# A change to a kernel

A Trainium2 kernel in raw Bass. Each change is traced through the code before it is run; then its result is given, and at the end why.

## The inputs

From the reference program:

~~~python
kernel_name = 'mk_seq_preln_d2_jaxref_r8_7530a3'
~~~

The reference program's inputs, by name, type and shape:

~~~text
L0_attn_h: float32 [4, 1024, 128]
L0_attn_Wqvk: float32 [128, 384]
L0_attn_Wo: float32 [128, 128]
L0_ffn_router_w: float32 [128, 8]
L0_ffn_gate_proj: float32 [8, 128, 352]
L0_ffn_up_proj: float32 [8, 128, 352]
L0_ffn_down_proj: float32 [8, 352, 128]
L1_attn_w_q: float32 [128, 128]
L1_attn_w_k: float32 [128, 32]
L1_attn_w_v: float32 [128, 32]
L1_attn_w_o: float32 [128, 128]
L1_attn_g: float32 [128]
L1_ffn_W1: float32 [128, 512]
L1_ffn_b1: float32 [512]
L1_ffn_quantum_phases: float32 [512]
L1_ffn_quantum_weights_real: float32 [512]
L1_ffn_quantum_weights_imag: float32 [512]
L1_ffn_W2: float32 [512, 128]
L1_ffn_b2: float32 [128]
~~~

## The kernel

This version passes the check below. Parts that the changes do not touch are left out, as marked.

~~~python
from contextlib import ExitStack
import numpy as np
import concourse.bass as bass
from concourse import mybir
F32 = mybir.dt.float32
I32 = mybir.dt.int32
BF16 = mybir.dt.bfloat16
ALU = mybir.AluOpType
ACT = mybir.ActivationFunctionType
AX = mybir.AxisListType.X
P = 128
B, S, D = 4, 1024, 128
H, HD, KV = 16, 8, 4
T = B * S // P
GT = 4
NG = T // GT
GW = GT * P
# ... lines 18 to 30 left out
FC = F1 // P
LN_EPS = 1e-5
RMS_EPS = float(np.finfo(np.float32).eps)
SCALE = 1.0 / float(np.sqrt(D))
# ... lines 35 to 45 left out
ROUND = 12582912.0
PI_IN = 3.1415925
TWO_ONES = float(np.uint32(0x3F803F80).view(np.float32))
AT_ONE = 1
class Chain:
    def __init__(self, eng, sem, own_wait=False):
        self.eng, self.sem, self.start, self.n, self.own_wait = eng, sem, 0, 0, own_wait
    def done(self, ins):
        self.n += 1
        ins.then_inc(self.sem, 1)
        self.eng.wait_ge(self.sem, self.start + self.n)
        if self.own_wait:
            self.eng.nop(nofuse=True)
# ... lines 59 to 95 left out
        assert list(count.values()) == [32, 4 * self.G, self.G, 1, 1, 2, 2, 2]
        self.readers = {u: [(k, h) for v, k, h in borrowed if v == u] for u in range(33)}
        return out
ORDERS = [
    "bbbaabbabapababbabbbappabbababbabbabapbcabbabpbabababtppbnababbabbabbappababbababbabbpbmasbbbappcatn",
    "bbbbaabbpbabbabbbabbabpbabbabpbababbpbbaabbpbbababpbbababpbabbabpcbababpbabbabpbababbpabbbtpnmsbbbaabbpbabbapbbbaappactn",
# ... lines 102 to 108 stand in the diff
    for kind, offset in offsets:
        for u, start in starts.items():
            table.setdefault(start + offset, []).append((kind, u))
    return table
def at(window, event):
    return 8 * window + event
# ... lines 115 to 157 left out
def build(nc, h_in, Wqvk, Wo0, router_w, gate_proj, up_proj, down_proj, w_q, w_k, w_v, w_o, g_rms,
# ... lines 159 to 163 left out
    returned = nc.dram_tensor("returned", (2 * B * S, D), F32, kind="Internal").ap()
    x_dram = h_in.rearrange("b (t p) d -> p (b t) d", p=P)
    out_dram = out.rearrange("b (t p) d -> p (b t) d", p=P)
    with ExitStack() as ctx:
        def sb(name, shape, dt=F32):
            return ctx.enter_context(nc.sbuf_tensor(name, shape, dt))
        def sem(name):
            return ctx.enter_context(nc.semaphore(name))
        x = sb("x", [P, T, D])
        attn = sb("attn", [P, T, D])
# ... lines 174 to 198 left out
        act1 = spare[:, B * S:B * S + FC * GW].rearrange("p (c n) -> p c n", c=FC)
        spare_k = K[:, :, :, :].rearrange("p s j n -> p (s j n)").bitcast(F32)
        hid, arg, turns = (spare_k[:, n * FC * GW:(n + 1) * FC * GW].rearrange("p (c n) -> p c n", c=FC)
                           for n in range(3))
        ident = sb("ident", [P, P])
# ... lines 204 to 214 left out
        wo1 = sb("wo1", [P, D])
# ... lines 216 to 218 left out
        b1c = sb("b1c", [P, FC])
# ... lines 220 to 233 left out
        stats = sb("stats", [P, GT, 6])
        mv = sb("mv", [P, GT, 2])
        rstd = sb("rstd", [P, GT])
        rtmp = sb("rtmp", [P, GT])
        power = sb("power", [P, GT])
        tokens = sb("tokens", [P, GT, D])
        tokens2 = rows_flat[:, 0:GW].rearrange("p (t d) -> p t d", t=GT)
        hT = sb("hT", [P, GW])
        aT = sb("aT", [P, GW])
# ... lines 243 to 246 left out
        parts_ahead = attn[:, :, :].rearrange("p t d -> p (t d)")[:, 0:2 * SPL * GW].bitcast(BF16)\
# ... lines 248 to 292 left out
        tc1 = sb("tc1", [P, FC])
        tc2 = sb("tc2", [P, FC])
        thr = sb("thr", [P, FC])
        thc = sb("thc", [P, FC])
        sin_th = sb("sin_th", [P, FC])
        cos_th = sb("cos_th", [P, FC])
        coef = sb("coef", [P, FC])
        argb = sb("argb", [P, FC])
        y = rows_flat[:, 2 * GT * ROW:2 * GT * ROW + GW].rearrange("p (t d) -> p t d", t=GT)
        ps = ctx.enter_context(nc.psum_tensor("ps", [P, 8, 512], F32))
# ... lines 303 to 308 left out
            room = (wg, wu)[(k - PR[0]) // 4]
            return room[:, :, :].rearrange("p e f -> p (e f)")[:, (k % 4) * HALF:(k % 4 + 1) * HALF]
        def turn_bank(unit):
            return 2 * (unit % 2)
        PV_BANK, B_BANKS = 6, (4, 5, 7)
        x_in = [sem(f"x_in{b}") for b in range(B)]
# ... lines 315 to 320 stand in the diff
                 "negmax_ready", "negmaxT_psum", "negmaxT_ready", "negmax_rows", "scoresT", "exp_done", "pv_done",
                 "o_copied", "o_turned", "attn_done")
        from_one = ("rstd_ready", "qk_sb", "v_taken", "rest_done", "split_done", "o_copied", "o_turned",
                    "attn_done")
        s = [{n: sem(f"{n}{l}") for n in names} for l in range(2)]
        for l in range(2):
            s[l]["parts_written"] = [sem(f"parts_written{l}_{k}") for k in range((4, 2)[l])]
        loaded = [[sem(f"loaded{l}_{k}") for k in range(SLOTS)] for l in range(2)]
        pre = {n: sem("pre_" + n) for n in
               ("turned", "copied", "small", "small_read", "stats", "rstd", "normed", "exped", "picked", "indexed",
                "tables")}
        scattered = [[sem(f"scattered{v}_{choice}") for choice in range(2)] for v in range(GU)]
        ex = {n: sem("ex_" + n) for n in
              ("turned", "h_ready", "gate", "up", "silu", "mul", "act_turned", "act_ready", "down", "y_ready", "target", "padded")}
        tile_in = [sem(f"tile_in{k}") for k in range(TS)]
        tile_out = [sem(f"tile_out{k}") for k in range(YS)]
# ... lines 337 to 344 stand in the diff
            (wg[:, :, :], gate_proj.rearrange("e d f -> d e f")), (wu[:, :, :], up_proj.rearrange("e d f -> d e f")),
            *[(wd[0:w, c, :, :], down_proj[:, f:f + w, :].rearrange("e f d -> f e d")) for c, (f, w) in enumerate(FCH)],
            (wq1[:, :], w_q), (wk1[:, :], w_k), (wv1[:, :], w_v), (wo1[:, :], w_o), (gcol[:, :], g_rms),
            (w1[:, :], W1), (w2[:, :, :], W2.rearrange("(c p) d -> p c d", p=P)), (b1c[:, :], b1),
            (th[:, :], phases), (wrl[:, :], w_real), (wim[:, :], w_imag),
            (b2r[:, :], b2.rearrange("(a d) -> a d", a=1).broadcast_to([P, D])), (ropeT[:, :], rope),
        ]
        starting = [s[l][n] for l in range(2) for n in from_one] + \
            [ff[n] for n in ("arg", "y_ready", "a_turned", "stored")]
# ... lines 354 to 356 left out
        def apart(eng):
            eng.nop(nofuse=True)
# ... lines 359 to 361 left out
        def _(sp):
# ... lines 363 to 365 left out
            for semaphore in starting:
                sp.sem_inc(semaphore, 1)
            for dst, source in weights:
                sp.dma_start(dst, source).then_inc(w_in, 16)
            sp.sem_inc(ff["y_out"], FC)
            def load_tile(g, t):
                n = TILES * g + t
                k = n % TS
                if t == 0:
                    sp.wait_ge(pre["tables"], g + 1)
                    sp.wait_ge(s[0]["o_turned"], 2 * (NQ - 3) + AT_ONE)
# ... lines 377 to 379 left out
                if n >= TS:
                    sp.wait_ge(ex["turned"], n - TS + 1)
                    sp.wait_ge(ex["y_ready"], n - TS + 1)
                    sp.wait_ge(ex["target"], n - TS + 1)
                row = sp.value_load(row_of[0:1, g, t:t + 1], min_val=0, max_val=(E + 1) * CAP - P)
                sp.dma_start(x_tile[:, k, :], dispatch[g][bass.ds(row, P), :]).then_inc(tile_in[k], 16)
# ... lines 386 to 395 left out
            for l in range(2):
                sl = s[l]
                def load(b, q):
                    for a in range(SPL):
                        heads = q_parts[l][a, :, bass.ts(b, S)].rearrange("(h i) n -> i h n", i=HD)
                        heads = heads[:, 4 * q:4 * q + 4, :] if l == 0 else heads[:, q:H:KV, :]
                        for r in range(SPL):
                            row = (a * SPL + r) * HD
                            sp.dma_start(Q[row:row + HD, q, :, :], heads).then_inc(loaded[l][q], 16)
                            keys = k_parts[l][r, :, bass.ts(b, S)].rearrange("(h i) n -> i h n", i=HD)
# ... lines 406 to 408 left out
                    sp.dma_start(V[:, q, :, 0:w], v1[:, bass.ts(b, 8), w * q:w * q + w]).then_inc(loaded[l][q], 16)
# ... lines 410 to 414 left out
                sp.wait_ge(sl["v_taken"], 2 + AT_ONE)
# ... lines 416 to 419 left out
                sp.wait_ge(sl["v_taken"], NG + AT_ONE)
# ... lines 421 to 424 left out
                def batch(b, final):
                    for q in range(4):
                        g = 4 * b + q
                        if q == 0 or not final:
                            sp.wait_ge(sl["o_turned"], 2 * g + AT_ONE)
# ... lines 430 to 443 left out
            for u in range(NG):
                sp.wait_ge(ff["y_ready"], u + 1 + AT_ONE)
                sp.dma_start(out_dram[:, bass.ts(u, GT), :], y[:, :, :]).then_inc(ff["stored"], 16)
            sp.wait_ge(ff["stored"], 16 * NG + AT_ONE)
        @block.gpsimd
        def _(pool):
            own = Chain(pool, pool_own, own_wait=True)
            def inverse_of_batch(b):
# ... lines 452 to 456 left out
                pool.sem_inc(rstd_first if b == 0 else s[0]["rstd_ready"], 1)
            own.done(pool.memset(ones_rows(0, 2), TWO_ONES))
            pool.sem_inc(k_ones, 1)
# ... lines 460 to 485 left out
            pool.sem_inc(consts, 1)
            def inverse(ready, done, u, tmp=rtmp[:, :], var=mv[:, :, 1], to=rstd[:, :]):
                pool.wait_ge(ready, u + 1)
                apart(pool)
                own.done(pool.tensor_scalar(tmp, var, LN_EPS, 1.0, ALU.add, ALU.mult))
                pool.tensor_tensor(to, tmp, power[:, :], ALU.pow).then_inc(done, 1)
            def scatter_rows(u, n):
# ... lines 493 to 496 left out
                apart(pool)
                to = bass.IndirectOffsetOnAxis(ap=index[:, v, n // GT, n % GT:n % GT + 1], axis=0)
                pool.indirect_dma_start(dispatch[u // GU][:, :], to, rows[:, u % 2, n // GT, n % GT, :], None)\
                    .then_inc(scattered[v][n // GT], 16)
            def inverse_rows(u):
                inverse(pre["stats"], pre["rstd"], u, rtmp_r[:, u, :], mv_r[:, u, :, 1], rstd_r[:, u, :])
            def second_copy(u):
                pool.wait_ge(pre["normed"], u + 1)
                if u >= 2:
                    rows_sent(pool, u - 2, 1)
                apart(pool)
                own.done(pool.tensor_scalar(rows[:, u % 2, 1, :, 0:D], rows[:, u % 2, 0, :, 0:D], 1.0, 0.0, ALU.mult, ALU.add))
                for choice in range(2):
                    own.done(pool.iota(rows[:, u % 2, choice, :, D].bitcast(I32), pattern=[[2 * P, GT]],
# ... lines 511 to 517 left out
            def scatter_tile(n):
                k = n % YS
                pool.wait_ge(ex["y_ready"], n + 1)
                pool.wait_ge(ex["target"], n + 1)
                apart(pool)
                at = bass.IndirectOffsetOnAxis(ap=target[:, n % TS:n % TS + 1], axis=0)
                pool.indirect_dma_start(returned[:, :], at, y_tile[:, k, :], None,
                                        bounds_check=2 * B * S - 1, oob_is_err=False).then_inc(tile_out[k], 16)
            def inverse_rms(u):
                pool.wait_ge(s[1]["stats_ready"], u + 1)
                apart(pool)
                var = mv1[:, :, 1]
                own.done(pool.tensor_scalar(rtmp1[:, :], var, LN_EPS, 1.0, ALU.add, ALU.mult))
                own.done(pool.tensor_tensor(rms[:, :], rtmp1[:, :], power[:, :], ALU.pow))
                own.done(pool.tensor_tensor(rtmp1[:, :], var, rms[:, :], ALU.mult))
                own.done(pool.tensor_tensor(rtmp1[:, :], rtmp1[:, :], rms[:, :], ALU.mult))
                own.done(pool.tensor_scalar(rtmp1[:, :], rtmp1[:, :], RMS_EPS, 1.0, ALU.add, ALU.mult))
                own.done(pool.tensor_tensor(rtmp1[:, :], rtmp1[:, :], power[:, :], ALU.pow))
                own.done(pool.tensor_tensor(rstd_all[:, bass.ts(u, GT)], rms[:, :], rtmp1[:, :], ALU.mult))
                pool.sem_inc(s[1]["rstd_ready"], 1)
            def write_parts(l):
                sl = s[l]
                rows_k = P if l == 0 else KV * HD
                for v in range(NG // 2):
                    for half in range(2):
# ... lines 543 to 545 left out
                        if l == 0 and u in (0, 1, 3):
                            inverse_of_batch((1, 2, None, 3)[u])
                        written = sl["parts_written"][u % len(sl["parts_written"])]
                        pool.wait_ge(sl["split_done"], 2 * u + 2 + AT_ONE)
                        pool.dma_start(q_parts[l][:, :, bass.ts(u, GW)].rearrange("c p n -> p c n"),
                                       parts_of(l, u)[:, 0, :, :]).then_inc(written, 16)
                        pool.dma_start(k_parts[l][:, :, bass.ts(u, GW)].rearrange("c p n -> p c n"),
# ... lines 553 to 558 stand in the diff
                for c in range(fills):
                    pool.wait_ge(s[0]["attn_done"], (g * fills + c) * 7 // 8 + 1 + AT_ONE)
                    place_of = dispatch[g][c * FILL * P:(c + 1) * FILL * P, :].rearrange("(p r) w -> p (r w)", p=P)
                    pool.dma_start(place_of, some).then_inc(filled, 16)
            pool.wait_ge(filled, 16 * NGRP * fills)
            for kind, u in EARLY_ROWS:
                if kind == "RS":
# ... lines 566 to 571 left out
            pool.wait_ge(s[0]["o_turned"], 2 * (NQ - 2) + AT_ONE)
            apart(pool)
            own.done(pool.memset(acts[:, :, F0:F0P], 0.0))
            pool.sem_inc(ex["padded"], 1)
            for g in range(NGRP):
                for t in range(TILES):
                    if g == 0:
                        route(1, t)
                    elif t in TAKE:
                        inverse_rms(TAKE.index(t))
                    if g or t >= 2:
                        scatter_tile(TILES * g + t - 2)
# ... lines 584 to 604 stand in the diff
                        add_b2(u - 1)
            inverse(ff["stats"], ff["rstd"], 0)
            inverse(ff["stats"], ff["rstd"], 1)
            feed_forward(0, before=False)
            for v in range(NG - 3):
                feed_forward(v + 1)
            feed_forward(NG - 2, more=False)
            feed_forward(NG - 1, following=False, more=False)
            feed_forward(NG, now=False, following=False, more=False)
        @block.tensor
        def _(pe):
            def turn(src, bank, done):
                for k in range(GT):
                    last = pe.transpose(ps[:, bank, k * P:(k + 1) * P], src[:, k, :], ident[:, :])
                last.then_inc(done, 1)
            def project(l):
                sl = s[l]
                if l == 0:
                    wq, wv, wk = (wqvk[:, n * D:(n + 1) * D] for n in range(3))
                    rk, wd_v = P, D
# ... lines 625 to 627 left out
                def turned(u, half):
                    pe.wait_ge(sl["normed"], u + 1)
                    turn(tokens, 4 * half, sl["turned"])
                def projected(u, half):
                    h, bank = (hT, aT)[half], 4 * half
                    pe.wait_ge(sl["h_ready"], u + 1)
                    if not isinstance(u, int) or u >= 2:
                        pe.wait_ge(read, 2 * u - 2 + AT_ONE)
                        pe.wait_ge(sl["v_taken"], u - 1 + AT_ONE)
# ... lines 637 to 642 left out
                turned(0, 0)
                turned(1, 1)
                projected(0, 0)
                for half in range(2):
                    projected(half + 1, 1 - half)
                    turned(half + 2, half)
                for v in range(NG // 2 - 2):
                    for half in range(2):
                        projected(2 * v + half + 3, 1 - half)
                        turned(2 * v + half + 4, half)
                projected(NG - 1, 1)
                pe.wait_ge(read, 2 * NG - 2 + AT_ONE)
                pe.wait_ge(sl["v_taken"], NG - 1 + AT_ONE)
            def attention(l):
# ... lines 657 to 675 left out
                def borrowed(k, g):
                    for kind, h in hd.readers[k]:
                        if kind == "ON":
                            pe.wait_ge(sl["attn_done"], 2 * g + h + 1 + AT_ONE)
# ... lines 680 to 701 left out
                def pv(g, q, m):
                    h, t = hd.groups[m]
                    c = hd.cols(m)
                    if t == 0:
                        pe.wait_ge(sl["o_copied"], 2 * g + h + AT_ONE)
# ... lines 707 to 720 left out
                def out_turn(g, h, bank):
                    pe.wait_ge(sl["o_copied"], 2 * g + h + 1 + AT_ONE)
# ... lines 723 to 738 left out
                def batch(b, final):
                    for q in range(4):
# ... lines 741 to 743 left out
                        for ev in hd.events:
                            if ev[0] == "B":
                                pass_b(g, q, ev[1], ev[2])
                            elif ev[0] == "A":
                                k = ev[1]
                                if k == 0:
                                    for kind, h in hd.readers[32]:
                                        assert kind == "ON"
                                        pe.wait_ge(sl["attn_done"], 2 * g + h - 1 + AT_ONE)
# ... lines 753 to 770 left out
                            elif ev[0] == "MT" and more_1:
                                free(ev[2], g)
                                pe.wait_ge(sl["attn_done"], 2 * g + ev[3] + AT_ONE)
                                negmax_turn(g + 1, turn_bank(ev[2]))
                            elif ev[0] == "OT":
                                free(ev[2], g)
                                pe.wait_ge(sl["attn_done"], 2 * g + ev[1] + AT_ONE)
                                pe.wait_ge(sl["negmaxT_ready"], g + 1 + (ev[3] if more_1 else 0))
                                out_turn(g, ev[1], turn_bank(ev[2]))
                pe.wait_ge(sl["rest_done"] if l == 0 else sl["qk_sb"], 2 * NG + AT_ONE)
                pe.wait_ge(sl["v_taken"], NG + AT_ONE)
# ... lines 782 to 784 left out
                pe.wait_ge(sl["attn_done"], 2 * NQ + AT_ONE)
# ... lines 786 to 791 left out
            def route(g, step):
                first, second = ((1, 3), (6, 7))[g]
                for kind, u in ROUTE["tensor"][g].get(step, ()):
                    if kind in ("T1", "T2"):
                        pe.wait_ge(pre["copied"], TURNS[kind, u])
                        if kind == "T1":
                            pe.wait_ge(s[0]["attn_done"], 2 * 4 * (u // 2 + 1) + AT_ONE)
                            turn(attn[:, u * GT:(u + 1) * GT, :], first, pre["turned"])
                        else:
                            pe.wait_ge(pre["normed"], u + 1)
# ... lines 802 to 824 left out
                    else:
                        last = pe.matmul(ps[:, second, 0:E], ones[:, :], count[:, GU, :], start=True, stop=True)
                    last.then_inc(pre["small"], 1)
            def turn_tile(n):
                k = n % TS
                pe.wait_ge(tile_in[k], 16 * (n // TS + 1))
                if n >= 1:
                    pe.wait_ge(ex["h_ready"], n)
                if n >= 4:
                    pe.wait_ge(ex["y_ready"], n - 3)
                pe.transpose(ps[:, 5, 0:P], x_tile[:, k, 0:D], ident[:, :]).then_inc(ex["turned"], 1)
# ... lines 836 to 840 left out
            def gate_tile(n, expert):
                par = n % 2
                pe.wait_ge(ex["h_ready"], n + 1)
                if n >= 2:
                    pe.wait_ge(ex["silu"], n - 1)
                pe.matmul(ps[:, par, 0:F0], hT_tile[:, par, :], wg[:, bass.ds(expert, 1), :].rearrange("p a f -> p (a f)"),
                          start=True, stop=True).then_inc(ex["gate"], 1)
            def up_tile(n, expert):
# ... lines 849 to 851 left out
                pe.matmul(ps[:, 2 + par, 0:F0], hT_tile[:, par, :],
                          wu[:, bass.ds(expert, 1), :].rearrange("p a f -> p (a f)"),
                          start=True, stop=True).then_inc(ex["up"], 1)
            def turn_acts(n):
# ... lines 856 to 858 left out
                for c in range(len(FCH)):
                    last = pe.transpose(ps[:, 4, c * P:(c + 1) * P], acts[:, n % 2, c * P:(c + 1) * P], ident[:, :])
                last.then_inc(ex["act_turned"], 1)
            def down_tile(n, expert):
                pe.wait_ge(ex["act_ready"], n + 1)
                pe.wait_ge(ex["h_ready"], min(n + 4, NGRP * TILES))
                if n >= 1:
                    pe.wait_ge(ex["y_ready"], n)
                for c, (f, w) in enumerate(FCH):
                    last = pe.matmul(ps[:, 5, P:2 * P], actsT[0:w, n % 2, c, :],
                                     wd[0:w, c, bass.ds(expert, 1), :].rearrange("p a d -> p (a d)"),
# ... lines 870 to 888 left out
                        down_tile(n - 2, expert.pop(n - 2))
                    if n < TILES:
                        route(1, n)
                turn_acts(last - 1)
                down_tile(last - 2, expert[last - 2])
                down_tile(last - 1, expert[last - 1])
# ... lines 895 to 911 stand in the diff
                    turn(tokens2, third, ff["turned"])
            def ff_hidden(u, c):
# ... lines 914 to 920 stand in the diff
                pe.wait_ge(ff["relu"], FC * u + c + 1)
                if c == 0:
                    pe.wait_ge(ff["y_ready"], u + AT_ONE)
                for k in range(GT):
                    last = pe.matmul(ps[:, 6, k * D:(k + 1) * D], act1[:, c, k * P:(k + 1) * P], w2[:, c, :],
                                     start=(c == 0 and k == 0), stop=(c == FC - 1), skip_group_check=True)
                last.then_inc(ff["y_out"], 1)
            def feed_forward(u, before=True, now=True, following=True, more=True):
# ... lines 929 to 951 stand in the diff
            pe.wait_ge(consts, 5)
            pe.wait_ge(w_in, 16 * len(weights))
# ... lines 954 to 959 stand in the diff
                feed_forward(v + 1)
            feed_forward(NG - 2, more=False)
            feed_forward(NG - 1, following=False, more=False)
            feed_forward(NG, now=False, following=False, more=False)
        @block.scalar
        def _(act):
            act.dma_start(wqvk[:, :], Wqvk).then_inc(wqvk_in, 16)
            for l in range(2):
                act.sem_inc(s[l]["exp_done"], 3)
            def project(l):
# ... lines 970 to 972 left out
                def input_of(u, half):
                    h = (hT, aT)[half]
                    act.wait_ge(sl["turned"], u + 1)
                    if not isinstance(u, int) or u >= 2:
                        act.wait_ge(sl["v_out"], u - 1)
                    if l == 0:
                        act.activation(h[:, :], ps[:, 4 * half, :], ACT.Copy).then_inc(sl["h_ready"], 1)
                    else:
                        act.activation(h[:, :], ps[:, 4 * half, :], ACT.Copy, scale=gcol[:, 0:1])\
                            .then_inc(sl["h_ready"], 1)
                def body(v, half, more):
# ... lines 984 to 987 left out
                    for n in range(2):
# ... lines 989 to 992 left out
                        else:
                            act.wait_ge(sl["qk_sb"], 2 * u + n + 1 + AT_ONE)
                            src = qk32[0:r, n, :]
                        act.activation(parts_of(l, u)[0:r, n, 0, :], src, ACT.Copy).then_inc(sl["hi_done"], 1)
                    act.wait_ge(sl["v_out"], u + 1)
                    act.activation(v1[:, bass.ts(u, GT), 0:nh * (HD + 1)]
                                   .rearrange("p t (h i) -> p t h i", i=HD + 1)[:, :, :, 0:HD],
                                   ps[:, 4 * half + 3, 0:GT * nh * HD].rearrange("p (t h i) -> p t h i", t=GT, i=HD),
                                   ACT.Copy).then_inc(sl["v_taken"], 1)
                    for n in range(2):
                        r = rows[n]
                        act.wait_ge(sl["rest_done"], 2 * u + n + 1 + AT_ONE)
                        act.activation(parts_of(l, u)[0:r, n, 1, :], rest[0:r, n, :], ACT.Copy)\
                            .then_inc(sl["mid_done"], 1)
                    if more:
# ... lines 1008 to 1020 left out
            def attention(l):
                sl, hd = s[l], LAYERS[l]
                G, nB = hd.G, 4 * hd.G
                def negmax_copy(g, bank):
# ... lines 1025 to 1027 left out
                    act.activation(negmaxT[:, :], ps[0:SPL * 32, bank, 0:P // 2].bitcast(BF16),
                                   ACT.Copy).then_inc(sl["negmaxT_ready"], 1)
                negmax_copy(0, turn_bank(1))
                def batch(b, final):
                    for q in range(4):
                        g = 4 * b + q
                        for ev in hd.events:
                            if ev[0] == "B":
# ... lines 1036 to 1041 left out
                                act.activation(prob(l, 4 * m + j)[:, c:HALF], ps[:, B_BANKS[(4 * m + j) % 3], c:HALF],
                                               ACT.Exp, scale=SCALE).then_inc(sl["exp_done"], 1)
                            elif ev[0] == "OC":
                                act.wait_ge(sl["pv_done"], G * g + hd.last_of_half[ev[1]] + 3)
                                act.activation(oT[:, :], ps[:, PV_BANK, :], ACT.Copy)\
# ... lines 1047 to 1049 left out
                            elif ev[0] == "PV" and final and q == 3 and ev[1] in EARLY["scalar"][l]:
                                ff_prepare(*EARLY["scalar"][l][ev[1]], early=True)
# ... lines 1052 to 1056 left out
            def route(g, step):
                first = (1, 6)[g]
                for kind, u in ROUTE["scalar"][g].get(step, ()):
# ... lines 1060 to 1065 left out
                    act.wait_ge(pre["turned"], COPIES[kind, u] + 1)
                    if u >= 1:
                        before = {"CP1": "WO", "CP2": "LG"}[kind], u - 1
                        act.wait_ge(pre["small"], SMALL[before] + 1)
                    act.activation((aT if kind == "CP1" else hT)[:, :], ps[:, first, :], ACT.Copy)\
                        .then_inc(pre["copied"], 1)
            def take_tile(n):
                act.wait_ge(ex["turned"], n + 1)
                if n >= 2:
                    act.wait_ge(ex["up"], n - 1)
                act.activation(hT_tile[:, n % 2, :], ps[:, 5, 0:P], ACT.Copy)\
                    .then_inc(ex["h_ready"], 1)
# ... lines 1078 to 1082 left out
            def weigh_tile(n):
# ... lines 1084 to 1088 left out
                act.activation(y_tile[:, k, :], ps[:, 5, P:2 * P], ACT.Copy, scale=x_tile[:, n % TS, D + 1:D + 2])\
                    .then_inc(ex["y_ready"], 1)
            def experts():
                take_tile(0)
                for n in range(NGRP * TILES):
# ... lines 1094 to 1100 left out
                    if n == TILES + SINES:
                        act.wait_ge(theta["reduced"], 1)
                        act.activation(sin_th[:, :], thr[:, :], ACT.Sin).then_inc(theta["sines"], 1)
                        act.activation(cos_th[:, :], thc[:, :], ACT.Sin).then_inc(theta["sines"], 1)
                for n in range(NGRP * TILES - 3, NGRP * TILES):
                    weigh_tile(n)
            def ff_prepare(u, stage, early=False):
                first, third = (1, 1) if early else (0, 7)
                if stage == 0:
                    act.wait_ge(ff["a_turned"], u + 1 + AT_ONE)
                    act.activation(aT[:, :], ps[:, first, :], ACT.Copy).then_inc(ff["a_ready"], 1)
                else:
                    act.wait_ge(ff["turned"], u + 1)
                    act.activation(hT_all[:, bass.ts(u, GW)], ps[:, third, :], ACT.Copy).then_inc(ff["h_ready"], 1)
            project(0)
            attention(0)
# ... lines 1117 to 1145 stand in the diff
                        sines(u - 1, FC - 1)
                    if c >= 2 and now:
# ... lines 1148 to 1153 stand in the diff
            feed_forward(NG - 2, more=False)
            feed_forward(NG - 1, following=False, more=False)
            feed_forward(NG, now=False, following=False, more=False)
        @block.vector
        def _(dve):
            own = Chain(dve, vec)
            dve.memset(ones_rows(2, 4), TWO_ONES).then_inc(k_ones, 1)
            for l in range(2):
                dve.sem_inc(s[l]["pv_done"], 2)
            def reduce_angle(dst, src):
                own.done(dve.tensor_scalar(tc1[:, :], src, 1.0 / TWO_PI, ROUND, ALU.mult, ALU.add))
                own.done(dve.tensor_scalar(tc1[:, :], tc1[:, :], ROUND, None, ALU.subtract))
                own.done(dve.scalar_tensor_tensor(tc2[:, :], tc1[:, :], -C1, src, ALU.mult, ALU.add))
                own.done(dve.scalar_tensor_tensor(tc2[:, :], tc1[:, :], -C2, tc2[:, :], ALU.mult, ALU.add))
                own.done(dve.tensor_scalar(dst, tc2[:, :], PI_IN, -PI_IN, ALU.min, ALU.max))
            def phases_terms():
                dve.wait_ge(w_in, 16 * len(weights))
                reduce_angle(thr[:, :], th[:, :])
                own.done(dve.tensor_scalar(thc[:, :], thr[:, :], float(np.pi / 2), None, ALU.add))
                own.done(dve.scalar_tensor_tensor(argb[:, :], b1c[:, :], 0.1, thr[:, :], ALU.mult, ALU.add))
                own.done(dve.tensor_scalar(argb[:, :], argb[:, :], 1.0 / TWO_PI, None, ALU.mult))
                reduce_angle(thc[:, :], thc[:, :])
                dve.tensor_copy(thc[:, :], thc[:, :]).then_inc(theta["reduced"], 1)
            def phases_coefficient():
                dve.wait_ge(theta["sines"], 2)
                own.done(dve.tensor_tensor(cos_th[:, :], cos_th[:, :], wrl[:, :], ALU.mult))
                own.done(dve.tensor_tensor(sin_th[:, :], sin_th[:, :], wim[:, :], ALU.mult))
                own.done(dve.tensor_tensor(cos_th[:, :], cos_th[:, :], sin_th[:, :], ALU.add))
                own.done(dve.scalar_tensor_tensor(coef[:, :], cos_th[:, :], 0.1, wim[:, :], ALU.mult, ALU.mult))
            def statistics(u, ready, to=mv):
                apart(dve)
                for k in range(GT):
                    last = dve.bn_stats(stats[:, k, :], x[:, u * GT + k, :])
                own.done(last)
                apart(dve)
                for k in range(GT):
                    last = dve.bn_aggr(to[:, k, :], stats[:, k, :])
                last.then_inc(ready, 1)
            def normalise(u, rstd_ready, dst, done):
                dve.wait_ge(rstd_ready, u + 1)
                for k in range(GT):
                    last = dve.tensor_scalar(dst[:, k, :], x[:, u * GT + k, :], mv[:, k, 0:1], rstd[:, k:k + 1],
                                             ALU.subtract, ALU.mult)
                last.then_inc(done, 1)
            def project(l):
                sl = s[l]
                rows = (P, P if l == 0 else KV * HD)
                def statistics_of_batch(b):
                    dve.wait_ge(x_in[b], 16)
                    apart(dve)
                    for k in range(BT):
                        last = dve.bn_stats(stats_b[:, k, :], x[:, b * BT + k, :])
                    own.done(last)
                    apart(dve)
                    for k in range(BT):
                        last = dve.bn_aggr(mv_all[:, b * BT + k, :], stats_b[:, k, :])
                    own.done(last)
                    dve.sem_inc(sl["stats_ready"], 1)
                def norm(u):
                    if l == 1:
                        dve.wait_ge(sl["rstd_ready"], u + 1 + AT_ONE)
                    elif u < 2:
                        dve.wait_ge(rstd_first, 1)
                    else:
                        dve.wait_ge(sl["rstd_ready"], u // 2 + AT_ONE)
                    if not isinstance(u, int) or u > 0:
                        dve.wait_ge(sl["turned"], u)
                    for k in range(GT):
                        last = dve.tensor_scalar(tokens[:, k, :], x[:, u * GT + k, :], mv_all[:, u * GT + k, 0:1],
                                                 rstd_all[:, bass.ds(u * GT + k, 1)], ALU.subtract, ALU.mult)
                    last.then_inc(sl["normed"], 1)
                def body(u, half, more):
                    src = [ps[0:rows[n], 4 * half + 1 + n, :] for n in range(2)]
                    if l == 1:
                        for n, out_sem in enumerate(("q_out", "k_out")):
                            dve.wait_ge(sl[out_sem], u + 1)
                            dve.wait_ge(sl["rest_done"], 2 * u + AT_ONE)
                            dve.tensor_tensor(qk32[0:rows[n], n, :], src[n], ropeT[0:rows[n], half * GW:(half + 1) * GW],
                                              ALU.mult).then_inc(sl["qk_sb"], 1)
# ... lines 1233 to 1235 left out
                    dve.wait_ge(sl["split_done"], 2 * u + AT_ONE)
# ... lines 1237 to 1240 left out
                    for n in range(2):
                        dve.wait_ge(sl["mid_done"], 2 * u + n + 1)
                        dve.tensor_tensor(parts_of(l, u)[0:rows[n], n, 2, :], rest[0:rows[n], n, :],
                                          parts_of(l, u)[0:rows[n], n, 1, :], ALU.subtract).then_inc(sl["split_done"], 1)
# ... lines 1245 to 1259 left out
            def attention(l):
# ... lines 1261 to 1277 left out
                def normalise_out(g, b, q, h, bank):
# ... lines 1279 to 1281 left out
                    dve.wait_ge(sl["o_turned"], 2 * g + h + 1 + AT_ONE)
# ... lines 1283 to 1287 left out
                    dve.tensor_tensor(dst, o[:, :, :, 0:HD], rden[:, :, :].unsqueeze(3).broadcast_to([P, 4, 4, HD]),
                                      ALU.mult).then_inc(sl["attn_done"], 1)
# ... lines 1290 to 1294 left out
                def batch(b, final):
                    for q in range(4):
                        g = 4 * b + q
                        more_1, more_2 = not (final and q == 3), not (final and q >= 2)
                        for ev in hd.events:
# ... lines 1300 to 1309 left out
                            elif ev[0] == "PV" and final and q == 3 and ev[1] in EARLY["vector"][l]:
                                dve.wait_ge(sl["attn_done"], 2 * 4 + AT_ONE)
# ... lines 1312 to 1322 left out
            def add_out(u, n, second):
                dve.wait_ge(pre["small"], n + 1)
                xs = x[:, u * GT:(u + 1) * GT, :]
# ... lines 1326 to 1331 left out
            def join_statistics(u):
# ... lines 1333 to 1335 left out
                last.then_inc(pre["stats"], 1)
            def norm_rows(u, half):
                if half == 0:
                    dve.wait_ge(pre["rstd"], u + 1)
# ... lines 1340 to 1344 left out
                if half == 1:
                    last.then_inc(pre["normed"], 1)
# ... lines 1347 to 1396 left out
            def place_rows(u, n, second):
                dve.wait_ge(pre["small"], n + 1)
                before = ps[:, second, 0:GT * E].rearrange("p (t e) -> p t e", t=GT)
# ... lines 1400 to 1415 left out
            def tile_table(kind, g, n, second):
# ... lines 1417 to 1444 left out
                else:
# ... lines 1446 to 1448 left out
                    dve.tensor_scalar(skip[:, g, :], t_row[:, :], SKIP, None, ALU.mult).then_inc(pre["tables"], 1)
            def route(g, step):
                second = (3, 7)[g]
                for kind, u in ROUTE["vector"][g].get(step, ()):
# ... lines 1453 to 1461 left out
                    elif kind == "SH":
                        shift_logits(u, n, second)
# ... lines 1464 to 1467 left out
                    elif kind == "IDX":
                        place_rows(u, n, second)
# ... lines 1470 to 1473 left out
                    else:
                        tile_table(kind, u, n, second)
            def multiply(n):
# ... lines 1477 to 1481 left out
                dve.tensor_tensor(acts[:, par, 0:F0], ps[:, 2 + par, 0:F0], gated[:, par, :], ALU.mult)\
# ... lines 1483 to 1489 left out
            def aim(n):
# ... lines 1491 to 1494 left out
                dve.tensor_tensor(target[:, k:k + 1], x_tile[:, k, D:D + 1].bitcast(I32), skip[:, g, t:t + 1], ALU.bitwise_or)\
                    .then_inc(ex["target"], 1)
            def combine(u):
                par = u % 2
                xs = x[:, u * GT:(u + 1) * GT, :]
                dve.wait_ge(y_loaded[par], 16 * (u // 2 + 1))
                own.done(dve.tensor_tensor(xs, xs, y_in[:, par, :, 0, :], ALU.add))
                tell(dve.tensor_tensor(xs, xs, y_in[:, par, :, 1, :], ALU.add), y_taken, u + 1)
# ... lines 1503 to 1520 left out
            def statistics_rms(u):
                dve.wait_ge(s[1]["rstd_ready"], u + AT_ONE)
                apart(dve)
                for k in range(GT):
                    last = dve.bn_stats(stats[:, k, :], x[:, u * GT + k, :])
                own.done(last)
                apart(dve)
                for k in range(GT):
                    last = dve.bn_aggr(mv1[:, k, :], stats[:, k, :])
# ... lines 1530 to 1548 stand in the diff
            experts()
            project(1)
# ... lines 1551 to 1563 stand in the diff
                dve.wait_ge(ff["added"], u + 1)
                dve.tensor_tensor(y[:, :, :], y[:, :, :], ps[:, 6, :].rearrange("p (t d) -> p t d", t=GT),
                                  ALU.add).then_inc(ff["y_ready"], 1)
            def feed_forward(u, before=True, now=True, following=True, more=True):
                for c in range(FC):
                    if c and now:
                        reduced(u, c - 1)
                    if c == 0 and before:
                        reduced(u - 1, FC - 1)
                    if c >= 2 and now:
# ... lines 1574 to 1582 stand in the diff
                feed_forward(v + 1)
            feed_forward(NG - 2, more=False)
            feed_forward(NG - 1, following=False, more=False)
            feed_forward(NG, now=False, following=False, more=False)
_INS = ["L0_attn_h", "L0_attn_Wqvk", "L0_attn_Wo", "L0_ffn_router_w", "L0_ffn_gate_proj", "L0_ffn_up_proj",
        "L0_ffn_down_proj", "L1_attn_w_q", "L1_attn_w_k", "L1_attn_w_v", "L1_attn_w_o", "L1_attn_g", "L1_ffn_W1",
        "L1_ffn_b1", "L1_ffn_quantum_phases", "L1_ffn_quantum_weights_real", "L1_ffn_quantum_weights_imag",
# ... lines 1590 to 1599 left out
def kernel(**inputs):
# ... lines 1601 to 1609 left out
    out = nc.dram_tensor("out_0_dram", (B, S, D), F32, kind="ExternalOutput").ap()
# ... lines 1611 to 1613 left out
~~~

## The check

Each version is built for the chip and then run in the instruction-level simulator with its race detector on. The run must end, and the outputs must be finite and agree with the reference within bounds. A version can fail by a data race, a semaphore race, a deadlock, NaN or inf, wrong values, a read of memory that it has not written, or a refusal by the build. The simulator fills memory that was never written with NaN and refuses most reads of bytes that still belong to an earlier tile.

## Change 1, to the kernel above

~~~diff
--- before.py
+++ after.py
@@ -102,7 +102,7 @@
 ]
 EARLY = {
     "tensor": [{}, {1: (0, 0), 3: (0, 1), 6: (0, 2), 7: (1, 0), 9: (1, 1)}],
-    "vector": [{}, {0: (0, 0), 3: (0, 1), 5: (0, 2), 6: (1, 0), 9: (1, 1), 11: (1, 2)}],
+    "vector": [{}, {3: (0, 1), 5: (0, 2), 9: (1, 1), 11: (1, 2)}],
     "scalar": [{}, {2: (0, 0), 7: (0, 1), 8: (1, 0)}],
 }
 def steps(table, offsets, starts):
@@ -315,6 +315,7 @@
         wqvk_in, w_in = sem("wqvk_in"), sem("w_in")
         consts, k_ones = sem("consts"), sem("k_ones")
         rstd_first = sem("rstd_first")
+        wo1_whole = sem("wo1_whole")
         vec, pool_own = sem("vector_own"), sem("gpsimd_own")
         names = ("normed", "turned", "h_ready", "stats_ready", "rstd_ready", "q_out", "k_out", "v_out",
                  "qk_sb", "v_taken", "hi_done", "rest_done", "mid_done", "split_done", "scores", "max_done",
@@ -337,8 +338,8 @@
         y_loaded = [sem(f"y_loaded{par}") for par in range(2)]
         y_taken, filled = sem("y_taken"), sem("filled")
         ff = {n: sem("ff_" + n) for n in
-              ("attn_staged", "a_turned", "a_ready", "wo_out", "added", "stats", "rstd", "normed", "turned", "h_ready",
-               "hidden", "arg", "hid", "turns", "reduced", "sine", "mixed", "relu", "y_out", "y_ready", "stored")}
+              ("a_turned", "a_ready", "wo_out", "x_kept", "added", "stats", "rstd", "normed", "turned", "h_ready",
+               "hidden", "arg", "reduced", "sine", "mixed", "relu", "y_out", "y_ready", "stored")}
         theta = {n: sem("theta_" + n) for n in ("reduced", "sines")}
         weights = [
             (wo0[:, :], Wo0), (wr[:, :], router_w),
@@ -553,6 +554,8 @@
                                        parts_of(l, u)[0:rows_k, 1, :, :]).then_inc(written, 16)
             write_parts(0)
             pool.wait_ge(w_in, 16 * len(weights))
+            own.done(pool.tensor_tensor(wo1[:, :], wo1[:, :], ident[:, :], ALU.add))
+            pool.sem_inc(wo1_whole, 1)
             some = wg[:, :, :].rearrange("p e f -> p (e f)")[:, 0:FILL * ROW]
             fills = (E + 1) * CAP // (FILL * P)
             for g in range(NGRP):
@@ -584,21 +587,15 @@
             for n in range(NGRP * TILES - 2, NGRP * TILES):
                 scatter_tile(n)
             write_parts(1)
-            def turn_counts(u, c):
-                pool.wait_ge(ff["arg"], FC * u + c + 1 + AT_ONE)
-                apart(pool)
-                own.done(pool.tensor_scalar(turns[:, c, :], arg[:, c, :], 1.0, ROUND, ALU.mult, ALU.add))
-                pool.tensor_scalar(turns[:, c, :], turns[:, c, :], -ROUND, 1.0,
-                                   ALU.add, ALU.mult).then_inc(ff["turns"], 1)
             def add_b2(u):
                 pool.wait_ge(ff["stored"], 16 * u + AT_ONE)
+                if u >= 2:
+                    pool.wait_ge(ff["x_kept"], u - 1)
                 pool.tensor_tensor(y[:, :, :], x[:, bass.ts(u, GT), :],
                                    b2r[:, :].unsqueeze(1).broadcast_to([P, GT, D]), ALU.add)\
                     .then_inc(ff["added"], 1)
             def feed_forward(u, before=True, now=True, following=True, more=True):
                 for c in range(FC):
-                    if now:
-                        turn_counts(u, c)
                     if c == 2 and more:
                         inverse(ff["stats"], ff["rstd"], u + 2)
                     if c == 1 and before:
@@ -895,17 +892,23 @@
             def ff_prepare(u, stage, early=False):
                 first, second, third = (1, 3, 1) if early else (0, 1, 7)
                 if stage == 0:
-                    pe.wait_ge(ff["attn_staged"], u + 1)
+                    pe.wait_ge(s[1]["attn_done"], 2 * 4 * (u // 2 + 1) + AT_ONE)
                     if early and u > 0:
                         pe.wait_ge(ff["h_ready"], u)
-                    turn(tokens, first, ff["a_turned"])
+                    if u > 0:
+                        pe.wait_ge(ff["a_ready"], u)
+                    turn(attn[:, u * GT:(u + 1) * GT, :], first, ff["a_turned"])
                 elif stage == 1:
                     pe.wait_ge(ff["a_ready"], u + 1)
+                    if not early:
+                        pe.wait_ge(ff["stats"], u)
+                        pe.wait_ge(ff["x_kept"], u - 2)
                     for k in range(GT):
-                        pe.matmul(ps[:, second, k * D:(k + 1) * D], aT[:, k * P:(k + 1) * P], wo1[:, :],
-                                  start=True, stop=False)
-                        last = pe.matmul(ps[:, second, k * D:(k + 1) * D], aT[:, k * P:(k + 1) * P], ident[:, :],
-                                         start=False, stop=True)
+                        last = pe.matmul(ps[:, second, k * D:(k + 1) * D], aT[:, k * P:(k + 1) * P], wo1[:, :],
+                                         start=True, stop=early)
+                        if not early:
+                            last = pe.matmul(ps[:, second, k * D:(k + 1) * D], ident[:, :], x[:, u * GT + k, :],
+                                             start=False, stop=True)
                     last.then_inc(ff["wo_out"], 1)
                 else:
                     pe.wait_ge(ff["normed"], u + 1)
@@ -914,7 +917,7 @@
                 if c == 0:
                     pe.wait_ge(ff["h_ready"], u + 1)
                 if not isinstance(u, int) or u > 0:
-                    pe.wait_ge(ff["hid"], FC * u + c + 1 - FC)
+                    pe.wait_ge(ff["mixed"], FC * u + c + 1 - FC)
                 pe.matmul(ps[:, 2 + c, :], w1[:, c * P:(c + 1) * P], hT_all[:, bass.ts(u, GW)],
                           start=True, stop=True).then_inc(ff["hidden"], 1)
             def ff_out(u, c):
@@ -929,23 +932,23 @@
                 if now:
                     ff_hidden(u, 0)
                     ff_hidden(u, 1)
+                if before:
+                    ff_out(u - 1, 0)
                 if following:
                     ff_prepare(u + 1, 2)
                 if more:
                     ff_prepare(u + 2, 0)
+                if now:
+                    ff_hidden(u, 2)
                 if before:
                     ff_out(u - 1, 1)
-                if now:
-                    ff_hidden(u, 2)
+                    ff_out(u - 1, 2)
                 if more:
                     ff_prepare(u + 2, 1)
                 if now:
                     ff_hidden(u, 3)
                 if before:
-                    ff_out(u - 1, 2)
                     ff_out(u - 1, 3)
-                if now:
-                    ff_out(u, 0)
             pe.wait_ge(consts, 4)
             pe.wait_ge(wqvk_in, 16)
             project(0)
@@ -954,6 +957,7 @@
             attention(0)
             experts()
             project(1)
+            pe.wait_ge(wo1_whole, 1)
             attention(1)
             feed_forward(0, before=False)
             for v in range(NG - 3):
@@ -1117,29 +1121,29 @@
             experts()
             project(1)
             attention(1)
+            def keep_x(u):
+                act.wait_ge(ff["stats"], u + 1)
+                act.activation(x[:, bass.ts(u, GT), :], ps[:, 1, :].rearrange("p (t d) -> p t d", t=GT), ACT.Copy)\
+                    .then_inc(ff["x_kept"], 1)
             def hidden(u, c):
                 act.wait_ge(ff["hidden"], FC * u + c + 1)
                 if not isinstance(u, int) or u > 0:
                     act.wait_ge(ff["relu"], FC * u + c + 1 - FC)
                 act.activation(arg[:, c, :], ps[:, 2 + c, :], ACT.Identity, bias=argb[:, c:c + 1],
                                scale=0.1 / TWO_PI).then_inc(ff["arg"], 1)
-                act.activation(hid[:, c, :], ps[:, 2 + c, :], ACT.Identity, bias=b1c[:, c:c + 1])\
-                    .then_inc(ff["hid"], 1)
             def sines(u, c):
                 act.wait_ge(ff["reduced"], FC * u + c + 1)
-                act.activation(arg[:, c, :], arg[:, c, :], ACT.Sin, scale=2.0 * PI_IN).then_inc(ff["sine"], 1)
+                act.activation(arg[:, c, :], arg[:, c, :], ACT.Sin, scale=-2.0 * PI_IN).then_inc(ff["sine"], 1)
             def relu(u, c):
                 act.wait_ge(ff["mixed"], FC * u + c + 1)
                 act.wait_ge(ff["y_out"], FC * u + c + 1)
-                act.activation(act1[:, c, :], arg[:, c, :], ACT.Relu).then_inc(ff["relu"], 1)
+                act.activation(act1[:, c, :], arg[:, c, :], ACT.Relu, bias=b1c[:, c:c + 1]).then_inc(ff["relu"], 1)
             def feed_forward(u, before=True, now=True, following=True, more=True):
                 for c in range(FC):
                     if now:
                         hidden(u, c)
-                    if c == 1 and following:
-                        ff_prepare(u + 1, 1)
-                    if c == 1 and more:
-                        ff_prepare(u + 2, 0)
+                    if c == 3 and more:
+                        keep_x(u + 2)
                     if c and now:
                         sines(u, c - 1)
                     if c == 0 and before:
@@ -1148,6 +1152,10 @@
                         relu(u, c - 2)
                     if c < 2 and before:
                         relu(u - 1, c + 2)
+                    if c == 1 and following:
+                        ff_prepare(u + 1, 1)
+                    if c == 1 and more:
+                        ff_prepare(u + 2, 0)
             feed_forward(0, before=False)
             for v in range(NG - 3):
                 feed_forward(v + 1)
@@ -1530,19 +1538,27 @@
                 own.done(last)
                 dve.tensor_copy(mv_all[:, bass.ts(u, GT), :], mv1[:, :, :]).then_inc(s[1]["stats_ready"], 1)
             def ff_prepare(u, stage, early=False):
-                second = 3 if early else 1
-                if stage == 0:
-                    dve.wait_ge(ff["a_turned"], u + AT_ONE)
-                    dve.tensor_copy(tokens[:, :, :], attn[:, bass.ts(u, GT), :]).then_inc(ff["attn_staged"], 1)
-                elif stage == 1:
+                if stage == 1 and early:
                     xs = x[:, bass.ts(u, GT), :]
                     dve.wait_ge(ff["wo_out"], u + 1)
-                    own.done(dve.tensor_tensor(xs, xs, ps[:, second, :].rearrange("p (t d) -> p t d", t=GT), ALU.add))
+                    own.done(dve.tensor_tensor(xs, xs, ps[:, 3, :].rearrange("p (t d) -> p t d", t=GT), ALU.add))
                     statistics(u, ff["stats"])
+                elif stage == 1:
+                    dve.wait_ge(ff["wo_out"], u + 1)
+                    dve.wait_ge(ff["rstd"], u)
+                    for k in range(GT):
+                        last = dve.bn_stats(stats[:, k, :], ps[:, 1, k * D:(k + 1) * D])
+                    own.done(last)
+                    apart(dve)
+                    for k in range(GT):
+                        last = dve.bn_aggr(mv[:, k, :], stats[:, k, :])
+                    last.then_inc(ff["stats"], 1)
                 else:
                     dve.wait_ge(ff["stats"], u + 1)
                     if not isinstance(u, int) or u > 0:
                         dve.wait_ge(ff["turned"], u)
+                    if u >= 2:
+                        dve.wait_ge(ff["x_kept"], u - 1)
                     normalise(u, ff["rstd"], tokens2, ff["normed"])
             project(0)
             attention(0)
@@ -1551,13 +1567,14 @@
             attention(1)
             dve.wait_ge(s[1]["attn_done"], 2 * NQ + AT_ONE)
             def reduced(u, c):
-                dve.wait_ge(ff["turns"], FC * u + c + 1)
-                dve.tensor_tensor(arg[:, c, :], arg[:, c, :], turns[:, c, :], ALU.subtract)\
+                dve.wait_ge(ff["arg"], FC * u + c + 1 + AT_ONE)
+                own.done(dve.tensor_scalar(turns[:, c, :], arg[:, c, :], ROUND, None, ALU.add))
+                dve.scalar_tensor_tensor(arg[:, c, :], turns[:, c, :], ROUND, arg[:, c, :], ALU.subtract, ALU.subtract)\
                     .then_inc(ff["reduced"], 1)
             def mixed(u, c):
                 dve.wait_ge(ff["sine"], FC * u + c + 1)
                 a = arg[:, c, :]
-                dve.scalar_tensor_tensor(a, a, coef[:, c:c + 1], hid[:, c, :], ALU.mult, ALU.add)\
+                dve.scalar_tensor_tensor(a, a, coef[:, c:c + 1], ps[:, 2 + c, :], ALU.mult, ALU.add)\
                     .then_inc(ff["mixed"], 1)
             def finish(u):
                 dve.wait_ge(ff["y_out"], FC * u + 2 * FC)
@@ -1574,9 +1591,11 @@
                         mixed(u, c - 2)
                     if c < 2 and before:
                         mixed(u - 1, c + 2)
-                    if c != 1 and more:
-                        ff_prepare(u + 2, max(0, c - 1))
-                    if c == 2 and before:
+                    if c == 0 and before and following:
+                        ff_prepare(u + 1, 2)
+                    if c == 2 and more:
+                        ff_prepare(u + 2, 1)
+                    if c == 3 and before:
                         finish(u - 1)
             feed_forward(0, before=False)
             for v in range(NG - 3):
~~~

### Trace

1. Hunks in order.
- EARLY["vector"] loses its two stage-0 entries.
- `wo1_whole` is added. The `ff` semaphores lose attn_staged, hid and turns and gain x_kept.
- Pool adds `ident` into `wo1`. It drops `turn_counts`, and `add_b2` waits on x_kept.
- PE stage 0 turns `attn` directly (bank 1 early, bank 0 late). Stage 1 late adds x through `ident` in bank 1. `ff_hidden` waits on mixed, `ff_out` calls are reordered, and PE waits `wo1_whole`.
- ACT gets `keep_x` (bank 1 to x), loses hid, negates the sine scale, gives relu the bias `b1c`, and moves `ff_prepare` later.
- DVE stage 0 goes and late stage 1 reads bank 1. `reduced` does the rounding, `mixed` reads banks 2 to 5, and the order of `finish` and `ff_prepare` changes.

2. wo1. Both operands are [128,128] fp32. Pool waits `w_in, 16 * len(weights)` first, so the load has landed. `own.done` waits for completion before `sem_inc(wo1_whole, 1)`, and PE waits for it before attention(1), hence before the early use. a@(Wo+I) equals the two old matmuls. The lines that fill `ident` are left out; PE already uses it in layer 0.

3. Early stage 0 on PE. Does bank 1 still hold scores now that DVE staging no longer gates it? `turn_bank` gives only banks 0 and 2, so out turns do not touch bank 1. The last group starts no further A passes, and its B passes need the maxima of its own A passes, so DVE's reads precede PV event 1. The score code itself is left out. For attn data, u=0 and u=1 wait for 2*4*1+1 = 9, the whole of batch 0 with the start value 1.

4. Early chain: (0,0) turned, ACT copies at 2, PE (0,1) at 3, DVE adds at 3, normalises at 5, PE turns at 6, ACT copies at 7. PE (1,0) waits h_ready 1 and a_ready 1, so bank 1 is free. (1,1) reuses bank 3 after PE saw normed 1, which follows DVE's read. `stop=early` closes those groups.

5. Leaving attention, do banks 0, 2 and 3 carry unread outputs? PE ends attention with `pe.wait_ge(sl["attn_done"], 2 * NQ + AT_ONE)`, so the outputs in turn banks 0 and 2 have been read. Bank 3's last reader is DVE's early (1,1), at an unchanged place in that stream; hidden(0,1) was issued there before too.

6. Late stage 1, u=2 in feed_forward(0): a_ready 3, stats 2, x_kept 0. A wait for zero holds at once; the ordinary memcpy form also starts with one. u=3 needs stats 3 and x_kept 1, which is keep_x(2). u=7 needs stats 7 and x_kept 5, keep_x(6). Bank 1 therefore goes PE, DVE, ACT, PE, each ordered: wo_out, then stats, then x_kept. No PSUM_COLLISION pair is left.

7. Accumulation in bank 1. For each k the order is start=True on wo1, then start=False with ident over the same columns. The Trainium skill's PSUM page says a first_mm clears bits of the whole bank but not data. Group k-1 is already finished when k starts, so nothing is lost. `ident.T @ x` is x with tokens on partitions, the same layout as aT.T @ wo1.

8. x. `keep_x(u)` overwrites x(u) after stats u+1, which follows wo_out u+1, so PE has finished reading. Later readers: normalise(u) waits x_kept u-1 and add_b2(u) waits u-1; keep_x(2) makes the count 1. For u below 2 DVE itself wrote x, and Pool has waited on stats in `inverse`.

9. mv, rstd, stats. DVE at u=2 waits rstd 2, so inverse(1) has read mv; normalise(1) is earlier in DVE's stream, and the `own.done` wait on the late bn_stats covers it before bn_aggr writes mv. Pool's inverse(2) needs stats 3, after normalise(1), so rstd is not overwritten early. stats to bn_aggr has `own.done`. The late bn_stats follows two waits without the `apart` used elsewhere; no printed line or rule makes that nop necessary for order. bn_stats takes one PSUM input, which is legal.

10. Which calls normalise? (0,2) and (1,2) are early at 5 and 11. feed_forward(0) skips it since before=False; feed_forward(1) does 2; feed_forward(6) does 7; feed_forward(7) has following=False. Each tile once. Stage 1 covers 2..7 from feed_forward(0..5), and keep_x the same.

11. Sine arithmetic. turns = arg+ROUND, stored as fp32 with `own.done`. Then (turns-ROUND)-arg = -frac, and ACT scale -2*PI_IN restores the sign, inside the sine range. `arg` starts at 1 through `starting`, matching 4u+c+1+AT_ONE. mixed gives coef*sin + psum; relu adds b1c. That matches the removed hid, whose b1c bias was applied before the same sum.

12. Banks 2 to 5. ACT reads at hidden, DVE at mixed after sine, and PE's next write waits mixed 4(u-1)+c+1. One input of mixed is PSUM, the other SBUF. Ordered. `turns` lies over K: DVE's first write follows arg, which follows PE's hidden matmul after attention.

13. Deadlock run, middle trip u=3.
- PE hidden 0 and 1 need mixed(2,0..1), done by DVE in trip 2. out(2,0) needs relu(2,0) from ACT trip 2 and y_ready 3, which is finish(1) at trip 2, c=3.
- prepare(4,2) needs normed 5: DVE c=0, needing rstd 5 from Pool trip 2 and x_kept 3 from keep_x(4) in ACT trip 2.
- prepare(5,0) needs a_ready 5, already there. hidden(3,2) and out(2,1), out(2,2) need mixed(2,2) and relu(2,2), at c=0.
- ACT c=1 needs reduced(3,0) and mixed(2,3), both DVE c=1, then turned 5 and a_turned, both issued by PE without a need for later ACT work.
- prepare(5,1) then gives wo_out 6 to DVE c=2. keep_x(5) at ACT c=3 needs only that. finish(2) at c=3 needs out(2,3), which needs relu(2,3) from ACT c=1.
No cycle.

14. Ends. Trip 0 has no `before` work and no wait depends on it. Trip 7: out(6,·) all issued, finish(6) at c=3. Trip 8: out(7,0) waits y_ready 8, met by finish(6). DVE does reduced(7,3), mixed(7,2), mixed(7,3), then finish(7). y_out starts at 4; relu(7,3) waits 32, met by out(6,3).

15. Buffers reused by PE and ACT. Bank 7 is rewritten after hidden(u,0), which waited h_ready u+1. Bank 0 is guarded by a_ready u. aT is rewritten only after a_turned, which PE issues after the previous stage 1. tokens2 is guarded by turned.

16. Weighing. No fault certain on any schedule appears. The riskiest new access is keep_x overwriting x from bank 1 while others use both; `act.wait_ge(ff["stats"], u + 1)` and PE's `x_kept, u - 2` close it. Left as residual risks are the missing `apart` before bn_stats, and bank 1's early reuse behind omitted lines. The forecast is a pass.

Verdict before the run: it passes the check (chance of passing: 80 in 100).

### Result

The version passed the check. It also gave the right result on a Trainium2 chip.

## Why change 1 passed

A near version failed with a data race:

~~~text
PsumBankConflict: PSUM bank conflict (core 0): Activation READ(ps) and the earlier DVE READ(ps) both use PSUM bank 1, partitions 0-31, and nothing orders them: the earlier instruction is DVE instruction #2224 and engine Activation is only synchronized with DVE instructions through #2220.
Prior Instruction I-31028 : DVE BNStats out=[dt.float32@stats_set+18:[[24, 128], [1, 6]]] in=[dt.float32@ps_set+896:[[4096, 128], [1, 128]]]  update:S[vector_own]++1
Current Instruction I-26061 : ACT Activation wait:S[ff_wo_out]>=3 out=[dt.float32@x_set+1024:[[4096, 128], [1, 512]]] in=[dt.float32@ps_set+512:[[4096, 128], [1, 512]], 0, 1, 0] func=ActivationFunctionType.Copy  update:S[ff_x_kept]++1
~~~

From that version to this one:

~~~diff
--- before.py
+++ after.py
@@ -1123,5 +1123,5 @@
             attention(1)
             def keep_x(u):
-                act.wait_ge(ff["wo_out"], u + 1)
+                act.wait_ge(ff["stats"], u + 1)
                 act.activation(x[:, bass.ts(u, GT), :], ps[:, 1, :].rearrange("p (t d) -> p t d", t=GT), ACT.Copy)\
                     .then_inc(ff["x_kept"], 1)
~~~

The easiest place to break is the new shared use of PSUM bank 1. For tiles 2 to 7, PE forms `wo1` product plus x there, DVE reads it with four `bn_stats`, and ACT reads the whole bank in `keep_x`. PE then reuses the bank.

`act.wait_ge(ff["stats"], u + 1)` keeps ACT out until the DVE reads are done. `stats` is incremented by the last `bn_aggr`, after `own.done(last)` has waited for the last `bn_stats`. PE's next late stage 1 waits on both `stats` and `x_kept`.

The near version waited on `wo_out` instead. PE raises that semaphore when the data is ready, so it releases DVE and ACT together. Its message shows this for u = 2. The ACT Copy, with wait `S[ff_wo_out]>=3`, reads from `ps_set+512`. DVE instruction #2224 reads `ps_set+896`, the k = 3 slice, and ACT is synchronized with DVE only through #2220.

Both accesses are reads. The message reports a bank conflict all the same, and the Trainium skill's PSUM page says that two different engines on one bank and quadrant collide, reads against reads included. The DVE and ACT reads therefore need an order although neither changes the data. The reported chip result for this version is correct output; the near version on a chip is not run.

The trace in hindsight. Step 6 decided it: bank 1 goes PE, DVE, ACT, PE, ordered by wo_out, stats and x_kept. The near version's message confirms the stats link.

Step 13 is false where it follows "gives wo_out 6 to DVE c=2" with "keep_x(5) at ACT c=3 needs only that". `keep_x(5)` waits for `stats` 6, which DVE raises after reading bank 1. The chain still has no cycle, since DVE reaches that at c = 2.

Step 3 rested partly on left-out score code, step 2 on the left-out filling of `ident`, and step 5 on bank 3's unchanged place in the stream. The pass settles, for the simulator, step 16's two doubts: the absent `apart` before the late `bn_stats`, and the early reuse of bank 1.

To carry over. When a change makes a second engine read a PSUM bank that another engine also reads, check that its wait is on a semaphore raised after the first reader finishes, not on the producer's semaphore that releases both.
